# A change to a kernel

A Trainium2 kernel in raw Bass. Each change is traced through the code before it is run; then its result is given, and at the end why.

## The inputs

The reference program's inputs, by name, type and shape:

~~~text
x: float32 [4, 256, 256]
ctx_1024: float32 [4, 256, 128]
g_xattn: float32 [2]
g_ffn: float32 [2]
L0_xattn_Wq: float32 [128, 128]
L0_xattn_bq: float32 [128]
L0_xattn_Wk: float32 [128, 128]
L0_xattn_bk: float32 [128]
L0_ffn_gate_w: float32 [1408, 256]
L0_ffn_down_w: float32 [256, 704]
L0_ffn_gate_norm_w: float32 [256]
L0_ffn_down_norm_w: float32 [704]
L1_xattn_Wq: float32 [256, 2048]
L1_xattn_Wk: float32 [128, 2048]
L1_xattn_Wv: float32 [128, 2048]
L1_xattn_Wo: float32 [2048, 256]
L1_xattn_gq: float32 [128]
L1_xattn_gk: float32 [128]
L1_ffn_gate_w: float32 [64, 256]
L1_ffn_gu_w: float32 [64, 128, 256]
L1_ffn_dp_w: float32 [64, 256, 64]
L1_ffn_sh_gate_w: float32 [64, 256]
L1_ffn_sh_up_w: float32 [64, 256]
L1_ffn_sh_down_w: float32 [256, 64]
L1_ffn_sh_gate1_w: float32 [1, 256]
~~~

## The kernel

This version passes the check below. Parts that the changes do not touch are left out, as marked.

~~~python
from contextlib import ExitStack
import concourse.bass as bass
from concourse import mybir
F32 = mybir.dt.float32
F32R = mybir.dt.float32r
BF16 = mybir.dt.bfloat16
ALU = mybir.AluOpType
ACT = mybir.ActivationFunctionType
AX = mybir.AxisListType
P = 128
BATCH, SEQ, HID, CDIM = 4, 256, 256, 128
TOK = BATCH * SEQ
TILES = TOK // P
KH = HID // P
INTER = 704
HALF = INTER // 2
KI = 6
TAIL = INTER - 5 * P
HEADS, D = 16, 128
PAIRS = HEADS // 2
GROUPS = PAIRS * BATCH
EXPERTS, TOPK, EI = 64, 8, 64
EPAIRS = EXPERTS // 2
LOGC = 66
EPS = 1e-5
MAGIC = 12582912.0
LOWEST = -3.0e38
EARLY = 4
def flamingo_kernel(nc, x_tok, ctx_tok, ctxT, qk0, bias0, gains, gate_wT, down_wT, down_tail,
                    norm_g1, norm_g2, gqk, head_qk, head_vo, router_w, expert_w, shared_w,
                    shared_down, outT, w_rows):
    with ExitStack() as ctx:
        def sb(name, shape, dt=F32):
            return ctx.enter_context(nc.sbuf_tensor(name, shape, dt))
        def sem(name):
            return ctx.enter_context(nc.semaphore(name))
        bank = [ctx.enter_context(nc.psum_tensor(f"bank{i}", [P, 512], F32)) for i in range(8)]
# ... lines 38 to 40 left out
        ident = sb("ident", [P, P])
        ident_b = sb("ident_b", [P, P], BF16)
# ... lines 43 to 45 left out
        minus_magic = sb("minus_magic", [P, 1])
# ... lines 47 to 55 left out
        mv = sb("mv", [P, TILES, 2])
        vare = sb("vare", [P, TILES])
        rstd = sb("rstd", [P, TILES])
# ... lines 59 to 109 left out
        pool_const = sem("pool_const")
        v_const, g_ctx = sem("v_const"), sem("g_ctx")
        a_ctx, a_tg = sem("a_ctx"), sem("a_tg")
        v_link = sem("v_link")
        link_n = [0]
        def link(dve, ins):
            link_n[0] += 1
# ... lines 117 to 124 stand in the diff
        def sf(name, shape, dt=F32):
            return bctx.enter_context(nc.sbuf_tensor(name, shape, dt))
        ctxT_raw = sf("ctxT_raw", [P, TOK])
        ctx_raw = sf("ctx_raw", [P, TILES, CDIM])
        wqk0 = sf("wqk0", [P, 2, D])
        g1 = sf("g1", [P, HID])
        g2 = sf("g2", [P, INTER])
        xT = sf("xT", [P, KH, TOK])
        gate_raw = sf("gate_raw", [P, KH, 2 * INTER])
        down_raw = sf("down_raw", [P, KI, HID])
# ... lines 135 to 145 stand in the diff
        silu_g, h_raw = hs[:, 0:2, :], hs[:, 2:4, :]
        flat = w2[:, :, :].rearrange("p i n -> p (i n)")
        qkA = flat[:, 0:2 * TOK].rearrange("p (i n) -> p i n", i=2)
# ... lines 149 to 157 stand in the diff
            return cctx.enter_context(nc.sbuf_tensor(name, shape, dt))
        back_hi = sc("back_hi", [P, PAIRS - EARLY, 768], F32R)
        back_lo = sc("back_lo", [P, PAIRS - EARLY, 768], F32R)
        m_hi, m_lo = sc("m_hi", [P, PAIRS, 2, HID], F32R), sc("m_lo", [P, PAIRS, 2, HID], F32R)
        qh, ql = sc("qh", [P, 2, 2, SEQ], F32R), sc("ql", [P, 2, 2, SEQ], F32R)
        kh, kl = sc("kh", [P, 2, 2, SEQ], F32R), sc("kl", [P, 2, 2, SEQ], F32R)
        q_raw = sc("q_raw", [P, 2, 2, 2, D])
        k_raw = sc("k_raw", [P, 2, 2, 2, D])
        k_sq = sc("k_sq", [P, 2, 2, D])
        att = sc("att", [P, 2, 2, 2, SEQ])
        attT_hi = sc("attT_hi", [P, 2, 2, SEQ], F32R)
        attT_lo = sc("attT_lo", [P, 2, 2, SEQ], F32R)
        o_hi, o_lo = sc("o_hi", [P, 2, SEQ], F32R), sc("o_lo", [P, 2, SEQ], F32R)
        cctx.close()
        t_S, t_T, t_O, t_Y, t_Q, t_K, t_TQ, t_TK, t_M = (sem(n) for n in (
            "t_S", "t_T", "t_O", "t_Y", "t_Q", "t_K", "t_TQ", "t_TK", "t_M"))
        a_exp, a_Thi, a_rawQ, a_sqQ, a_rawK, a_hiQ, a_hiK, a_Ohi, a_Mhi, a_Whi = (sem(n) for n in (
            "a_exp", "a_Thi", "a_rawQ", "a_sqQ", "a_rawK", "a_hiQ", "a_hiK", "a_Ohi", "a_Mhi", "a_Whi"))
        v_max, v_shift_c, v_Tlo, v_Y, v_inv, v_Qlo, v_Klo, v_sqK, v_mk, v_mq, v_Olo, v_Mlo, v_gk = (
            sem(n) for n in ("v_max", "v_shift_c", "v_Tlo", "v_Y", "v_inv", "v_Qlo", "v_Klo", "v_sqK", "v_mk",
                             "v_mq", "v_Olo", "v_Mlo", "v_gk"))
        g_rk, g_rq, g_kn, g_att, g_Wlo = sem("g_rk"), sem("g_rq"), sem("g_kn"), sem("g_att"), sem("g_Wlo")
        dctx = ExitStack()
        def sd(name, shape, dt=F32):
            return dctx.enter_context(nc.sbuf_tensor(name, shape, dt))
        gate_s = sd("gate_s", [P, 2, 512])
        prod = sd("prod", [P, 2, 512])
        inter = sd("inter", [P, 2, 512])
        inter_hi, inter_lo = sd("inter_hi", [P, 2, 512], F32R), sd("inter_lo", [P, 2, 512], F32R)
        w_all = sd("w_all", [P, 4, 512])
        e_more = sd("e_more", [P, 768])
        s_hi, s_lo = sd("s_hi", [P, 2, KH, EI], F32R), sd("s_lo", [P, 2, KH, EI], F32R)
        sdn_hi, sdn_lo = sd("sdn_hi", [EI, HID], F32R), sd("sdn_lo", [EI, HID], F32R)
        xT_end = sd("xT_end", [P, KH, TOK])
        final = sd("final", [P, 2, 2, 512])
        dctx.close()
        t_log, v_log, v_shift, a_wexp, v_wt, t_xT, a_xT, g_rw, a_rw, g_Elo = (sem(n) for n in (
            "t_log", "v_log", "v_shift", "a_wexp", "v_wt", "t_xT", "a_xT", "g_rw", "a_rw", "g_Elo"))
        t_wk, a_wk, l_wrows = sem("t_wk"), sem("a_wk"), sem("l_wrows")
        l_wall = [sem(f"l_wall{i}") for i in range(4)]
        t_G, t_U, t_W, t_D, t_F, a_silu, a_Ihi, a_Ehi, v_mul1, v_mul2, v_Ilo, v_Elo, v_out = (sem(n) for n in (
# ... lines 199 to 202 left out
        SBK, TBK, OBK, YBK, QBK, KBK = [0, 1], [2, 3], 4, 5, 6, 7
# ... lines 204 to 220 left out
        def _(sp):
# ... lines 222 to 240 left out
            def load_qk(p):
                sp.wait_ge(g_Wlo, p - 1)
                sp.dma_start(raw[:, p % 2, :], head_qk[p]).then_inc(l_hqk[p % 2], 16)
            def load_vo(p):
                sp.wait_ge(t_M, p)
                sp.dma_start(wvo_raw[:, :], head_vo[p]).then_inc(l_hvo, 16)
            for p in range(2, EARLY + 2):
                load_qk(p)
            for p in range(1, EARLY - 1):
                load_vo(p)
                load_qk(p + EARLY + 1)
            for p in range(EARLY - 1, PAIRS):
                load_vo(p)
            for q in range(2):
                sp.wait_ge(g_Wlo, PAIRS - 1 + q)
                sp.dma_start(e_raw(q), expert_w[q]).then_inc(l_exp[q], 16)
            def spread_rows(r, e, t):
                for h in range(2):
                    row = w_rows[bass.ds(e * 2 + h, 1), t * 512:(t + 1) * 512].rearrange("a n -> (a n)")
                    sp.dma_start(w_all[h * EI:(h + 1) * EI, r, :],
# ... lines 261 to 311 left out
        def _(pool):
# ... lines 313 to 319 left out
            def power(k, src, dst, n):
                pool.wait_ge(v_pow, k + 1)
                pool.tensor_tensor(dst, src, minus_half[:, 0:n], ALU.pow).then_inc(g_pow, 1)
            def low_w(p):
                pool.wait_ge(a_Whi, p + 1)
                pool.tensor_tensor(w_lo(p), raw[:, p % 2, :], f(w_hi(p)), ALU.subtract).then_inc(g_Wlo, 1)
# ... lines 326 to 337 left out
            low_w(3)
            pool.wait_ge(l_g2, 16)
            for i in range(TILES):
                pool.wait_ge(v_h1, 2 * i + 2)
                pool.tensor_tensor(w2[:, i, :], h_raw[:, i % 2, :], g2[:, :], ALU.mult).then_inc(g_w2, 1)
# ... lines 343 to 349 stand in the diff
                pool.tensor_tensor(rk[:, :], msq[:, 4:8], minus_half[:, 0:4], ALU.pow).then_inc(g_rk, 1)
                pool.wait_ge(g_rk, n + 1)
                k = k_raw[:, n % 2, :, :, :].rearrange("p t h d -> p (t h) d")
                pool.tensor_tensor(k, k, rk[:, :].unsqueeze(2).broadcast_to([P, 4, D]),
                                   ALU.mult).then_inc(g_kn, 1)
# ... lines 355 to 358 left out
            def normalise_att(n, h):
                pool.wait_ge(v_inv, n * 2 + h + 1)
                a = att[:, n % 2, h, :, :]
# ... lines 362 to 373 stand in the diff
            for g in range(GROUPS):
                n = g + 4
                if n - 1 < GROUPS:
                    rms_k(n - 1)
                if g + 1 < GROUPS:
                    for h in range(2):
                        normalise_att(g + 1, h)
                if n - 1 < GROUPS:
                    rms_q(n - 1)
                if g + EARLY + 1 < PAIRS:
                    low_w(g + EARLY + 1)
                if g == 9:
# ... lines 386 to 405 stand in the diff
                                          u[:, 2 * j + t, k * P:(k + 1) * P], ident[:, :])
                mm.then_inc(t_u, 1)
# ... lines 408 to 461 left out
            pe.wait_ge(a_abs, 3)
# ... lines 463 to 474 stand in the diff
                pe.wait_ge(a_gw, 1)
                if i >= 1:
                    pe.wait_ge(a_s1, i)
                for c in range(4):
                    if c == 2 and i >= 1:
                        pe.wait_ge(v_h1, 2 * i)
                    for k in range(KH):
                        mm = pe.matmul(bank[c][:, 0:HALF], qT[:, i % 2, k, :],
                                       gate_t[:, k, c * HALF:(c + 1) * HALF], start=k == 0, stop=k == KH - 1)
# ... lines 484 to 514 stand in the diff
                return split_mm(pe, out, lhs_hi[:, c:c + P], lhs_lo[:, c:c + P], w_hi(p)[:, w0:w0 + 256],
                                w_lo(p)[:, w0:w0 + 256], k == 0, last)
            def proj_q(n, bk=QBK, fresh=False):
                b, p = n // PAIRS, n % PAIRS
# ... lines 519 to 530 left out
            def proj_k(n, bk=KBK, fresh=False):
# ... lines 532 to 540 left out
            def turn_q(n, bk=QBK):
                pe.wait_ge(a_rawQ, n + 1)
                for h in range(2):
                    for t in range(2):
                        mm = pe.transpose(bank4(bk)[:, h, t * P:(t + 1) * P], q_raw[:, n % 2, t, h, :],
                                          ident[:, :])
                mm.then_inc(t_TQ, 1)
            def turn_k(n, bk=KBK):
                pe.wait_ge(g_kn, n + 1)
                for h in range(2):
                    for t in range(2):
                        mm = pe.transpose(bank4(bk)[:, h, t * P:(t + 1) * P], k_raw[:, n % 2, t, h, :],
                                          ident[:, :])
                mm.then_inc(t_TK, 1)
            def scores(n):
# ... lines 556 to 595 left out
            def fuse_vo(p, bk=KBK):
                pe.wait_ge(l_hvo, p * 16 + 16)
                for h in range(2):
                    mm = pe.matmul(bank4(bk)[:, h, :], wvo_raw[:, h * P:(h + 1) * P],
                                   wvo_raw[:, 256 + h * 256:512 + h * 256], start=True, stop=True)
                mm.then_inc(t_M, 1)
# ... lines 602 to 633 left out
            def experts_down(par, slot, t, s, start=False):
                pe.wait_ge(v_Ilo, s + 1)
                for hb in range(2):
                    c = 512 + hb * P
# ... lines 638 to 682 stand in the diff
                    scores(g + 1)
                if g + 2 < GROUPS:
                    pe.wait_ge(a_sqQ, 4 * min(n, GROUPS))
                    turn_q(g + 2)
                pe.wait_ge(a_rawK, min(n, GROUPS))
# ... lines 688 to 801 left out
        def _(act):
            def copy_rows(first, j, bk):
                act.wait_ge(t_u, first * 4 + j + 1)
                dst = xnT_hi if first else xT
                act.activation(dst[:, :, j * 256:(j + 1) * 256], bank4(bk), ACT.Copy).then_inc(
                    a_u if first else c_u, 1)
# ... lines 808 to 810 left out
            for i in range(2):
                for h in range(2):
                    act.wait_ge(t_qkA, 2 * i + h + 1)
                    act.activation(qkA[:, i, h * 512:(h + 1) * 512], bank[2 * i + h][:, :], ACT.Identity,
                                   bias=bqk[:, i:i + 1]).then_inc(a_qkA, 1)
# ... lines 816 to 826 left out
            def split_w(p):
                act.wait_ge(l_hqk[p % 2], (p // 2) * 16 + 16)
                act.activation(w_hi(p), raw[:, p % 2, :], ACT.Copy).then_inc(a_Whi, 1)
# ... lines 830 to 854 left out
            act.activation(hs[0:TAIL, 0, 0:HID], down_raw[0:TAIL, 5, :], ACT.Abs,
                           accum_out=absum[0:TAIL, 2:3]).then_inc(a_abs, 1)
            act.wait_ge(l_ctx, 16)
            act.activation(ctx_hi[:, :, :], ctx_raw[:, :, :], ACT.Copy).then_inc(a_ctx, 1)
            act.wait_ge(pool_const, 5)
            act.wait_ge(v_gr, 1)
            act.activation(gate_t[:, :, :], gate_raw[:, :, :], ACT.Identity, bias=minus_magic[:, 0:1]).then_inc(a_gw, 1)
            split_w(2)
            split_w(3)
            act.activation(spare[:, :], tg[:, 0:1], ACT.Silu)
            def copy_q1(i):
                act.wait_ge(t_q1, i + 1)
# ... lines 867 to 873 stand in the diff
                if i + 1 < TILES:
                    copy_q1(i + 1)
                act.wait_ge(t_y1, i + 1)
                if i >= 2:
                    act.wait_ge(v_h1, 2 * (i - 1))
# ... lines 879 to 882 left out
                if i >= 1:
                    act.wait_ge(v_h1, 2 * i)
                    act.activation(junk[:, :], h_raw[:, (i - 1) % 2, :], ACT.Square,
                                   accum_out=sumh[:, i - 1:i]).then_inc(a_h1, 1)
                    act.wait_ge(a_h1, i)
            act.wait_ge(v_dr, 1)
            act.activation(down_t[0:TAIL, 5, :], down_raw[0:TAIL, 5, :], ACT.Identity,
                           bias=minus_magic[0:TAIL, 0:1])
            act.activation(down_t[:, 0:5, :], down_raw[:, 0:5, :], ACT.Identity,
                           bias=minus_magic[:, 0:1]).then_inc(a_dw, 1)
# ... lines 893 to 903 stand in the diff
                act.activation(q_raw[:, n % 2, :, :, :].rearrange("p t h d -> p (t h d)"), bank[bk][:, :],
                               ACT.Copy).then_inc(a_rawQ, 1)
            def square_q(n, bk=QBK):
                act.wait_ge(a_rawQ, n + 1)
                wait(act, v_mq, n - 1)
                for c in range(4):
                    sq = bank[bk][:, c * D:(c + 1) * D]
                    act.activation(sq, sq, ACT.Square,
                                   accum_out=ssq[:, n % 2, c:c + 1]).then_inc(a_sqQ, 1)
            def raw_k(n, bk=KBK):
                act.wait_ge(t_K, n + 1)
                wait(act, t_TK, n - 1)
                act.activation(k_raw[:, n % 2, :, :, :].rearrange("p t h d -> p (t h d)"), bank[bk][:, :],
                               ACT.Copy).then_inc(a_rawK, 1)
            def high_q(n, bk=QBK):
                act.wait_ge(t_TQ, n + 1)
                wait(act, t_S, n * 2 - 2)
                act.activation(qh[:, :, n % 2, :], bank4(bk), ACT.Copy).then_inc(a_hiQ, 1)
            def high_k(n, bk=KBK):
                act.wait_ge(t_TK, n + 1)
                wait(act, t_S, n * 2 - 2)
                act.activation(kh[:, :, n % 2, :], bank4(bk), ACT.Copy, scale=gk[:, 0:1]).then_inc(a_hiK, 1)
            def exps(n, h):
                act.wait_ge(v_shift_c, n + 1)
                wait(act, t_T, n * 2 - 2)
                for t in range(2):
                    act.activation(att[:, n % 2, h, t, :], bank4(SBK[h])[:, t, :], ACT.Exp,
                                   bias=shift[:, n % 2, h, t:t + 1], scale=rq[:, n % 4, t * 2 + h:t * 2 + h + 1],
                                   accum_out=rowsum[:, n % 2, h, t:t + 1]).then_inc(a_exp, 1)
            def high_m(p, bk=KBK):
                act.wait_ge(t_M, p + 1)
                act.activation(m_hi[:, p, :, :], bank4(bk), ACT.Copy, scale=tg[:, 1:2]).then_inc(a_Mhi, 1)
# ... lines 936 to 946 left out
            def split_e(q):
                act.wait_ge(l_exp[q % 4], (q // 4) * 16 + 16)
                act.activation(e_hi[:, q % 4, :], e_raw(q % 4), ACT.Copy).then_inc(a_Ehi, 1)
            def silu(slot, s, rows=P):
                act.wait_ge(t_G, s + 1)
                wait(act, v_mul1, s - 1)
                act.activation(gate_s[0:rows, slot, :], bank[GB][0:rows, :], ACT.Silu).then_inc(a_silu, 1)
# ... lines 954 to 996 stand in the diff
                    high_q(g + 2)
                if g + 1 < PAIRS:
                    high_m(g + 1)
                if g in (19, 20):
                    copy_rows(2, g - 19, KBK)
# ... lines 1002 to 1022 left out
                wait(act, t_Y, g * 2)
                act.activation(o_hi[:, :, :], bank4(OBK), ACT.Copy).then_inc(a_Ohi, 1)
                if n < GROUPS:
                    raw_k(n)
                if g + EARLY + 1 < PAIRS:
                    split_w(g + EARLY + 1)
                if g == 8:
                    act.wait_ge(l_router, 16)
                    act.activation(r_hi[:, :, :], r_raw[:, :, :], ACT.Copy).then_inc(a_rw, 1)
                if g == 23:
                    weight_exps(0)
# ... lines 1034 to 1094 left out
            silu(1, 2 * EPAIRS + 1, EI)
            act.wait_ge(t_D, 2 * EPAIRS - 1)
# ... lines 1097 to 1105 stand in the diff
                link(dve, ins)
                for i in range(i0, i1):
                    ins = dve.bn_aggr(mv[:, i, :], stats[:, i, :])
                link(dve, ins)
            def ask_rstd(i0, i1):
                dve.tensor_scalar(vare[:, i0:i1], mv[:, i0:i1, 1], EPS, None, ALU.add).then_inc(v_pow, 1)
            def normalise(i0, i1):
                for i in range(i0, i1):
                    dve.tensor_scalar(u[:, i, :], x[:, i, :], mv[:, i, 0:1], rstd[:, i:i + 1], ALU.subtract,
                                      ALU.mult).then_inc(v_u, 1)
            def low_rows(first, j, bk):
                dve.wait_ge(a_u, (first - 1) * 4 + j + 1)
                c = slice(j * 256, (j + 1) * 256)
                dve.tensor_tensor(xnT_lo[:, :, c], bank4(bk), f(xnT_hi[:, :, c]),
                                  ALU.subtract).then_inc(c_u, 1)
# ... lines 1121 to 1124 left out
            dve.tensor_copy(ident_b[:, :], ident[:, :]).then_inc(v_const, 1)
            dve.tensor_copy(ones_r[:, :], ones[:, 0:EI]).then_inc(v_const, 1)
            def max_A(b):
                dve.wait_ge(t_eA, b + 1)
# ... lines 1129 to 1135 stand in the diff
            normalise(4, TILES)
            def norm_A(b):
# ... lines 1138 to 1172 left out
            T = tinyB
            dve.tensor_scalar(T[:, 0, :], mv[:, :, 1], 1.0 + EPS, EPS * EPS, ALU.mult, ALU.add).then_inc(v_pow, 1)
            dve.wait_ge(l_g1, 16)
            for i in range(TILES):
                ins = dve.scalar_tensor_tensor(w1[:, i, :], x[:, i, :], mv[:, i, 0:1], g1[:, :], ALU.subtract,
# ... lines 1178 to 1196 stand in the diff
                dve.tensor_reduce(amax2[:, i:i + 1], w2[:, i, :], AX.X, ALU.max,
                                  apply_absolute_value=True).then_inc(v_amax, 1)
            def scale_up(i):
                dve.tensor_scalar(w2[:, i, :], w2[:, i, :], T[:, 2, i:i + 1], MAGIC, ALU.mult,
                                  ALU.add).then_inc(v_r2, 1)
            def ask_rms2(i0, i1):
                dve.wait_ge(a_h1, i1)
                dve.tensor_scalar(T[:, 5, i0:i1], sumh[:, i0:i1], 1.0 / INTER, EPS, ALU.mult, ALU.add).then_inc(v_pow, 1)
# ... lines 1205 to 1211 stand in the diff
                link(dve, dve.scalar_tensor_tensor(T[:, 2, c], T[:, 7, c], 127.0, T[:, 6, c], ALU.mult, ALU.mult))
                link(dve, dve.tensor_scalar(T[:, 5, c], T[:, 3, c], 1.0 / 127.0, wsc[:, 1:2], ALU.mult, ALU.mult))
                link(dve, dve.tensor_scalar(T[:, 7, c], T[:, 5, c], tg[:, 2:3], None, ALU.mult))
            for i in range(TILES):
# ... lines 1216 to 1223 left out
                if i >= 2:
                    dve.wait_ge(a_h1, i - 1)
                    dve.wait_ge(g_w2, i - 1)
                for c in range(2):
                    cs = slice(c * HALF, (c + 1) * HALF)
                    dve.scalar_tensor_tensor(h_raw[:, i % 2, cs], bank[2 + c][:, 0:HALF], T[:, 4, i:i + 1],
                                             silu_g[:, i % 2, cs], ALU.mult, ALU.mult).then_inc(v_h1, 1)
# ... lines 1231 to 1241 stand in the diff
            dve.tensor_scalar(gk[:, :], gqk_raw[:, 0:1], gqk_raw[:, 1:2], float(D) ** -0.5, ALU.mult,
# ... lines 1243 to 1272 stand in the diff
                                  ALU.subtract).then_inc(v_Qlo, 1)
            def low_k(n, bk=KBK):
                dve.wait_ge(a_hiK, n + 1)
                dve.scalar_tensor_tensor(kl[:, :, n % 2, :], bank4(bk), gk[:, 0:1], f(kh[:, :, n % 2, :]), ALU.mult,
                                         ALU.subtract).then_inc(v_Klo, 1)
            def mean_k(n):
                dve.wait_ge(a_rawK, n + 1)
# ... lines 1280 to 1293 left out
            def row_max(n, h):
                dve.wait_ge(t_S, n * 2 + h + 1)
                wait(dve, a_exp, n * 4 - 4)
                dve.tensor_reduce(rowmax[:, n % 2, h, :], bank4(SBK[h]), AX.X, ALU.max,
                                  negate=True).then_inc(v_max, 1)
            def row_shift(n):
                dve.wait_ge(v_max, n * 2 + 2)
                dve.wait_ge(g_rq, n + 1)
                dve.tensor_tensor(shift[:, n % 2, :, :], rowmax[:, n % 2, :, :],
                                  rq[:, n % 4, :].rearrange("p (t h) -> p h t", t=2), ALU.mult).then_inc(v_shift_c, 1)
# ... lines 1304 to 1317 left out
            def low_m(p, bk=KBK):
                dve.wait_ge(a_Mhi, p + 1)
                dve.scalar_tensor_tensor(m_lo[:, p, :, :], bank4(bk), tg[:, 1:2], f(m_hi[:, p, :, :]), ALU.mult,
                                         ALU.subtract).then_inc(v_Mlo, 1)
# ... lines 1322 to 1360 left out
            def times_shared(slot, s, t):
# ... lines 1362 to 1364 left out
                dve.tensor_tensor(inter[0:EI, slot, :], prod[0:EI, slot, :], bank[2][0:EI, :],
                                  ALU.mult).then_inc(v_mul2, 1)
            def times_loaded(slot, s, par, turn):
# ... lines 1368 to 1370 left out
                dve.tensor_tensor(inter[:, slot, :], prod[:, slot, :], w_all[:, par, :], ALU.mult).then_inc(v_mul2, 1)
            def low_inter(slot, s, rows=P):
# ... lines 1373 to 1400 stand in the diff
                    row_max(g + 1, 0)
# ... lines 1402 to 1425 left out
                if g % PAIRS == 0 and g:
                    add_output(g // PAIRS - 1)
                if g == 17:
                    dve.wait_ge(v_Y, 2)
# ... lines 1430 to 1436 stand in the diff
                if g == 24:
# ... lines 1438 to 1460 left out
            def finish(t):
                for hb in range(2):
                    dve.wait_ge(t_F, 2 * t + hb + 1)
                    dve.scalar_tensor_tensor(final[:, hb, t, :], bank[ACC[hb][t]][:, :], tg[:, 3:4],
                                             xT_end[:, hb, t * 512:(t + 1) * 512], ALU.mult, ALU.add).then_inc(v_out, 1)
            for q in range(2, 16):
                step(q, q % 2, q, q + 2, q // 4)
                if q == 2:
                    tile_stats(4, 6)
                if q == 3:
# ... lines 1471 to 1477 stand in the diff
                if q in (6, 7):
                    low_rows(2, q - 4, TBK[q - 6])
# ... lines 1480 to 1558 left out
~~~

## The check

Each version is built for the chip and then run in the instruction-level simulator with its race detector on. The run must end, and the outputs must be finite and agree with the reference within bounds. A version can fail by a data race, a semaphore race, a deadlock, NaN or inf, wrong values, a read of memory that it has not written, or a refusal by the build. The simulator fills memory that was never written with NaN and refuses most reads of bytes that still belong to an earlier tile.

## Change 1, to the kernel above

~~~diff
--- before.py
+++ after.py
@@ -117,8 +117,7 @@
             ins.then_inc(v_link, 1)
             dve.wait_ge(v_link, link_n[0])
         v_pow, g_pow = sem("v_pow"), sem("g_pow")
-        pow_n = [0]
-        v_u, t_u, a_u, c_u = sem("v_u"), sem("t_u"), sem("a_u"), sem("c_u")
+        v_u, g_u, t_u, a_u, c_u = sem("v_u"), sem("g_u"), sem("t_u"), sem("a_u"), sem("c_u")
         t_qkA, a_qkA, t_eA, v_mA, a_eA, v_nA, t_aA, a_aA, t_oA, v_xA = (sem(n) for n in (
             "t_qkA", "a_qkA", "t_eA", "v_mA", "a_eA", "v_nA", "t_aA", "a_aA", "t_oA", "v_xA"))
         bctx = ExitStack()
@@ -135,11 +134,9 @@
         gate_t = sf("gate_t", [P, KH, 2 * INTER], BF16)
         down_t = sf("down_t", [P, KI, HID], BF16)
         w1 = sf("w1", [P, TILES, HID])
-        q1 = sf("q1", [P, TILES, HID], BF16)
         qT = sf("qT", [P, 2, KH, P], BF16)
         hs = sf("hs", [P, 4, INTER])
         w2 = sf("w2", [P, TILES, INTER])
-        q2 = sf("q2", [P, 2, INTER], BF16)
         hT = sf("hT", [P, 2, KI, P], BF16)
         junk = sf("junk", [P, INTER])
         bctx.close()
@@ -149,9 +146,9 @@
         attA = flat[:, 2 * TOK:4 * TOK].rearrange("p (b m n) -> p b m n", b=BATCH, m=2)
         attT_A = flat[:, 4 * TOK:5 * TOK].rearrange("p (s j n) -> p s j n", s=2, j=2)
         a_abs, t_abs, a_gw, a_dw = sem("a_abs"), sem("t_abs"), sem("a_gw"), sem("a_dw")
-        v_q1, t_q1, a_q1, t_y1, t_z1, a_s1, v_h1, a_h1 = (sem(n) for n in (
-            "v_q1", "t_q1", "a_q1", "t_y1", "t_z1", "a_s1", "v_h1", "a_h1"))
-        v_r2, a_r2, t_q2, a_q2, t_y2, v_xB = (sem(n) for n in ("v_r2", "a_r2", "t_q2", "a_q2", "t_y2", "v_xB"))
+        t_q1, a_q1, t_y1, t_z1, a_s1, v_h1, a_h1 = (sem(n) for n in (
+            "t_q1", "a_q1", "t_y1", "t_z1", "a_s1", "v_h1", "a_h1"))
+        v_r2, t_q2, a_q2, t_y2, v_xB = (sem(n) for n in ("v_r2", "t_q2", "a_q2", "t_y2", "v_xB"))
         v_gr, v_dr, v_r1, v_amax, g_w2, v_abs = (sem(n) for n in ("v_gr", "v_dr", "v_r1", "v_amax", "g_w2", "v_abs"))
         cctx = ExitStack()
         def sc(name, shape, dt=F32):
@@ -343,7 +340,11 @@
                 if i == 4:
                     power(2, tinyB[:, 5, 0:4], tinyB[:, 6, 0:4], 4)
             power(3, tinyB[:, 5, 4:8], tinyB[:, 6, 4:8], 4)
-            power(4, vare[:, 0:2], rstd[:, 0:2], 2)
+            def normalise(i0, k):
+                pool.wait_ge(g_pow, k + 1)
+                for i in range(i0, i0 + 2):
+                    pool.tensor_scalar(u[:, i, :], x[:, i, :], mv[:, i, 0:1], rstd[:, i:i + 1], ALU.subtract,
+                                       ALU.mult).then_inc(g_u, 1)
             def rms_k(n):
                 pool.wait_ge(v_mk, n + 1)
                 wait(pool, g_kn, n)
@@ -362,12 +363,19 @@
                 pool.tensor_tensor(a, a, rowinv[:, n % 2, h, :].unsqueeze(2).broadcast_to([P, 2, SEQ]),
                                    ALU.mult).then_inc(g_att, 1)
             rms_k(0)
+            rms_k(1)
+            power(4, vare[:, 0:2], rstd[:, 0:2], 2)
+            normalise(0, 4)
             low_w(EARLY)
-            power(5, vare[:, 2:8], rstd[:, 2:8], 6)
-            rms_k(1)
+            power(5, vare[:, 2:4], rstd[:, 2:4], 2)
+            normalise(2, 5)
             rms_q(0)
             rms_k(2)
+            power(6, vare[:, 4:6], rstd[:, 4:6], 2)
+            normalise(4, 6)
             rms_q(1)
+            power(7, vare[:, 6:8], rstd[:, 6:8], 2)
+            normalise(6, 7)
             normalise_att(0, 0)
             normalise_att(0, 1)
             rms_q(2)
@@ -386,20 +394,20 @@
                     pool.wait_ge(a_rw, 1)
                     pool.tensor_tensor(r_lo[:, :, :], r_raw[:, :, :], f(r_hi[:, :, :]), ALU.subtract).then_inc(g_rw, 1)
                 if g == 17:
-                    power(6, vare[:, 0:4], rstd[:, 0:4], 4)
+                    power(8, vare[:, 0:4], rstd[:, 0:4], 4)
                 if g in (27, 28):
                     q = g - 27
                     pool.wait_ge(a_Ehi, q + 1)
                     pool.tensor_tensor(e_lo[:, q, :], e_raw(q), f(e_hi[:, q, :]),
                                        ALU.subtract).then_inc(g_Elo, 1)
-            power(7, vare[:, 4:8], rstd[:, 4:8], 4)
+            power(9, vare[:, 4:8], rstd[:, 4:8], 4)
             pool.wait_ge(a_rw, 3)
             pool.tensor_tensor(s_lo[:, :, :, :], s_raw[:, :, :, :], f(s_hi[:, :, :, :]), ALU.subtract).then_inc(g_rw, 1)
             pool.tensor_tensor(sdn_lo[:, :], sdn_raw[:, :], f(sdn_hi[:, :]), ALU.subtract).then_inc(g_rw, 1)
         @block.tensor
         def _(pe):
             def turn_rows(first, j, bk):
-                pe.wait_ge(v_u, first * 8 + 2 * j + 2)
+                pe.wait_ge(*((v_u, 2 * j + 2), (g_u, 2 * j + 2), (v_u, 8 + 2 * j + 2))[first])
                 for k in range(KH):
                     for t in range(2):
                         mm = pe.transpose(bank4(bk)[:, k, t * P:(t + 1) * P],
@@ -463,12 +471,12 @@
             pe.wait_ge(v_xA, 4)
             sum_abs([(P, 1), (TAIL, 2)], 1)
             def turn_q1(i):
-                pe.wait_ge(v_q1, i + 1)
+                pe.wait_ge(v_r1, i + 1)
                 if i >= 2:
                     pe.wait_ge(a_q1, i - 1)
-                bk = bank[4 + i % 2][:, :].bitcast(BF16)
                 for k in range(KH):
-                    mm = pe.transpose(bk[:, k * P:(k + 1) * P], q1[:, i, k * P:(k + 1) * P], ident_b[:, :])
+                    mm = pe.transpose(bank[4 + i % 2][:, k * P:(k + 1) * P], w1[:, i, k * P:(k + 1) * P],
+                                      ident[:, :])
                 mm.then_inc(t_q1, 1)
             def gate_up(i):
                 pe.wait_ge(a_q1, i + 1)
@@ -484,31 +492,29 @@
                     if c == 1:
                         mm.then_inc(t_y1, 1)
                 mm.then_inc(t_z1, 1)
-            pe.wait_ge(v_const, 2)
             turn_q1(0)
             for i in range(TILES):
                 if i + 1 < TILES:
                     turn_q1(i + 1)
                 gate_up(i)
             def turn_q2(i):
-                pe.wait_ge(a_r2, i + 1)
-                if i >= 2:
-                    pe.wait_ge(a_q2, i - 1)
-                bk = bank[6 + i % 2][:, :].bitcast(BF16)
-                for k in range(KI):
-                    n = P if k < 5 else TAIL
-                    mm = pe.transpose(bk[0:n, k * P:(k + 1) * P], q2[:, i % 2, k * P:k * P + n], ident_b[:, :])
-                mm.then_inc(t_q2, 1)
-            def down(i):
-                pe.wait_ge(a_q2, i + 1)
-                pe.wait_ge(a_dw, 1)
+                pe.wait_ge(v_r2, i + 1)
                 if i >= 2:
                     pe.wait_ge(v_xB, i - 1)
                 else:
                     pe.wait_ge(a_q1, TILES)
                 for k in range(KI):
                     n = P if k < 5 else TAIL
-                    mm = pe.matmul(bank[4 + i % 2][:, 0:HID], hT[0:n, i % 2, k, :], down_t[0:n, k, :],
+                    bk, c = (4, k) if k < 4 else (2, k - 4)
+                    mm = pe.transpose(bank[bk + i % 2][0:n, c * P:(c + 1) * P], w2[:, i, k * P:k * P + n],
+                                      ident[:, :])
+                mm.then_inc(t_q2, 1)
+            def down(i):
+                pe.wait_ge(a_q2, i + 1)
+                pe.wait_ge(a_dw, 1)
+                for k in range(KI):
+                    n = P if k < 5 else TAIL
+                    mm = pe.matmul(bank[2 + i % 2][:, HID:2 * HID], hT[0:n, i % 2, k, :], down_t[0:n, k, :],
                                    start=k == 0, stop=k == KI - 1)
                 mm.then_inc(t_y2, 1)
             def project(out, lhs_hi, lhs_lo, c, p, w0, k, last):
@@ -638,45 +644,53 @@
                     mm = split_mm(pe, bank[ACC[hb][t]][:, :], e_hi[:, par, c:c + P], e_lo[:, par, c:c + P],
                                   inter_hi[:, slot, :], inter_lo[:, slot, :], start, False)
                 mm.then_inc(t_D, 1)
+            pe.wait_ge(g_ctx, 1)
+            pe.wait_ge(v_abs, 2)
+            proj_k(0, 7, True)
+            proj_k(1, 6, True)
+            pe.wait_ge(a_s1, TILES)
+            fuse_vo(0, 1)
             turn_q2(0)
-            for i in range(TILES):
-                if i + 1 < TILES:
-                    turn_q2(i + 1)
-                down(i)
-                if i == 4:
-                    pe.wait_ge(g_ctx, 1)
-                    proj_k(0, 0, True)
-                if i == 5:
-                    proj_k(1, 1, True)
-                if i == 6:
-                    turn_rows(1, 0, 2)
-            fuse_vo(0, 3)
-            pe.wait_ge(a_q2, TILES - 1)
-            proj_q(0, 6, True)
-            turn_k(0, 2)
+            turn_q2(1)
+            proj_k(2, 0, True)
+            down(0)
+            turn_k(0, 7)
+            down(1)
+            turn_q2(2)
+            turn_k(1, 6)
+            down(2)
+            turn_q2(3)
+            pe.wait_ge(v_Mlo, 1)
+            turn_rows(1, 0, 1)
+            down(3)
+            turn_q2(4)
+            pe.wait_ge(a_rawK, 3)
+            proj_q(0, 0, True)
+            pe.wait_ge(v_Klo, 1)
+            proj_q(1, 7, True)
+            down(4)
+            proj_k(3, 1, True)
+            turn_q2(5)
+            pe.wait_ge(a_sqQ, 4)
+            turn_q(0, 0)
+            pe.wait_ge(v_Klo, 2)
+            proj_q(2, 6, True)
+            down(5)
+            turn_q2(6)
+            pe.wait_ge(a_sqQ, 8)
+            turn_q(1, 7)
+            down(6)
+            turn_q2(7)
+            pe.wait_ge(a_rawK, 4)
+            scores(0)
+            pe.wait_ge(v_Qlo, 2)
+            proj_q(3, 7, True)
+            down(7)
+            pe.wait_ge(a_q2, TILES)
+            turn_rows(1, 1, 4)
+            turn_rows(1, 2, 5)
             pe.wait_ge(v_xB, TILES)
-            proj_k(2, 5, True)
-            proj_q(1, 4, True)
-            pe.wait_ge(v_Mlo, 1)
-            turn_k(1, 3)
-            pe.wait_ge(a_sqQ, 4)
-            turn_q(0, 6)
-            pe.wait_ge(a_q2, TILES)
-            proj_k(3, 7, True)
-            pe.wait_ge(a_rawK, 1)
-            proj_q(2, 0, True)
-            pe.wait_ge(v_Qlo, 1)
-            turn_q(1, 6)
-            pe.wait_ge(a_rawK, 2)
-            proj_q(3, 1, True)
-            pe.wait_ge(v_Klo, 1)
-            turn_rows(1, 1, 2)
-            pe.wait_ge(a_sqQ, 16)
-            scores(0)
-            pe.wait_ge(v_Klo, 2)
-            turn_rows(1, 2, 3)
-            pe.wait_ge(a_rawK, 3)
-            turn_rows(1, 3, 5)
+            turn_rows(1, 3, 2)
             for g in range(GROUPS):
                 n = g + 4
                 if g + 1 < GROUPS:
@@ -867,7 +881,7 @@
                 if i >= 2:
                     act.wait_ge(t_z1, i - 1)
                 act.activation(qT[:, i % 2, :, :].rearrange("p k n -> p (k n)"),
-                               bank[4 + i % 2][:, :].bitcast(BF16)[:, 0:HID], ACT.Copy).then_inc(a_q1, 1)
+                               bank[4 + i % 2][:, 0:HID], ACT.Identity, bias=minus_magic[:, 0:1]).then_inc(a_q1, 1)
             act.wait_ge(a_abs, 3)
             copy_q1(0)
             for i in range(TILES):
@@ -893,11 +907,14 @@
             act.wait_ge(v_h1, 2 * TILES)
             act.activation(junk[:, :], h_raw[:, 1, :], ACT.Square,
                            accum_out=sumh[:, TILES - 1:TILES]).then_inc(a_h1, 1)
-            def round_q2(i):
-                act.wait_ge(v_r2, i + 1)
+            def copy_q2(i):
+                act.wait_ge(t_q2, i + 1)
                 if i >= 2:
-                    act.wait_ge(t_q2, i - 1)
-                act.activation(q2[:, i % 2, :], w2[:, i, :], ACT.Identity, bias=minus_magic[:, 0:1]).then_inc(a_r2, 1)
+                    act.wait_ge(t_y2, i - 1)
+                act.activation(hT[:, i % 2, 0:4, :].rearrange("p k n -> p (k n)"), bank[4 + i % 2][:, :],
+                               ACT.Identity, bias=minus_magic[:, 0:1])
+                act.activation(hT[:, i % 2, 4:6, :].rearrange("p k n -> p (k n)"), bank[2 + i % 2][:, 0:2 * P],
+                               ACT.Identity, bias=minus_magic[:, 0:1]).then_inc(a_q2, 1)
             def raw_q(n, bk=QBK):
                 act.wait_ge(t_Q, n + 1)
                 wait(act, t_TQ, n - 1)
@@ -954,43 +971,39 @@
             def high_inter(slot, s, rows=P):
                 act.wait_ge(v_mul2, s + 1)
                 act.activation(inter_hi[0:rows, slot, :], inter[0:rows, slot, :], ACT.Copy).then_inc(a_Ihi, 1)
-            round_q2(0)
-            for i in range(TILES):
-                if i + 1 < TILES:
-                    round_q2(i + 1)
-                act.wait_ge(t_q2, i + 1)
-                if i >= 2:
-                    act.wait_ge(t_y2, i - 1)
-                bk = bank[6 + i % 2][:, :].bitcast(BF16)
-                act.activation(hT[:, i % 2, 0:5, :].rearrange("p k n -> p (k n)"), bk[:, 0:5 * P], ACT.Copy)
-                act.activation(hT[0:TAIL, i % 2, 5, :], bk[0:TAIL, 5 * P:6 * P], ACT.Copy).then_inc(a_q2, 1)
-                if i == 6:
-                    raw_k(0, 0)
-            raw_k(1, 1)
-            split_w(EARLY)
             act.activation(spare[:, :], tg[:, 0:1], ACT.Exp)
-            copy_rows(1, 0, 2)
-            high_m(0, 3)
-            raw_q(0, 6)
-            square_q(0, 6)
-            raw_k(2, 5)
-            raw_q(1, 4)
+            raw_k(0, 7)
+            copy_q2(0)
+            raw_k(1, 6)
+            copy_q2(1)
+            high_m(0, 1)
             act.wait_ge(v_gk, 1)
-            high_k(0, 2)
-            square_q(1, 4)
-            high_q(0, 6)
-            raw_k(3, 7)
-            raw_q(2, 0)
-            high_k(1, 3)
-            square_q(2, 0)
-            high_q(1, 6)
-            raw_q(3, 1)
-            square_q(3, 1)
-            copy_rows(1, 1, 2)
+            high_k(0, 7)
+            copy_q2(2)
+            raw_k(2, 0)
+            high_k(1, 6)
+            copy_rows(1, 0, 1)
+            copy_q2(3)
+            raw_q(0, 0)
+            square_q(0, 0)
+            copy_q2(4)
+            raw_k(3, 1)
+            raw_q(1, 7)
+            square_q(1, 7)
+            high_q(0, 0)
+            copy_q2(5)
+            raw_q(2, 6)
+            copy_q2(6)
+            high_q(1, 7)
+            square_q(2, 6)
+            copy_q2(7)
             for h in range(2):
                 exps(0, h)
-            copy_rows(1, 2, 3)
-            copy_rows(1, 3, 5)
+            raw_q(3, 7)
+            square_q(3, 7)
+            copy_rows(1, 1, 4)
+            copy_rows(1, 2, 5)
+            copy_rows(1, 3, 2)
             for g in range(GROUPS):
                 n = g + 4
                 if g + 2 < GROUPS:
@@ -1097,9 +1110,8 @@
             high_inter(1, 2 * EPAIRS + 1, EI)
         @block.vector
         def _(dve):
-            def ask_pow():
-                pow_n[0] += 1
-                dve.wait_ge(g_pow, pow_n[0])
+            def ask_pow(k):
+                dve.wait_ge(g_pow, k + 1)
             def tile_stats(i0, i1):
                 for i in range(i0, i1):
                     ins = dve.bn_stats(stats[:, i, :], x[:, i, :])
@@ -1129,7 +1141,7 @@
                 dve.tensor_reduce(nmA[:, b, :], bank4(b), AX.X, ALU.max, negate=True).then_inc(v_mA, 1)
             max_A(0)
             max_A(1)
-            ask_pow()
+            ask_pow(0)
             normalise(0, 4)
             max_A(2)
             max_A(3)
@@ -1178,19 +1190,15 @@
                                                ALU.mult)
             link(dve, ins)
             link(dve, dve.tensor_reduce(T[:, 3, :], w1[:, :, :], AX.X, ALU.max, apply_absolute_value=True))
-            ask_pow()
+            ask_pow(1)
             link(dve, dve.tensor_tensor(T[:, 5, :], T[:, 3, :], T[:, 1, :], ALU.mult))
             link(dve, dve.tensor_scalar(T[:, 6, :], T[:, 5, :], EPS, None, ALU.max))
             link(dve, dve.reciprocal(T[:, 7, :], T[:, 6, :]))
             link(dve, dve.scalar_tensor_tensor(T[:, 3, :], T[:, 7, :], 127.0, T[:, 1, :], ALU.mult, ALU.mult))
             dve.tensor_scalar(T[:, 4, :], T[:, 6, :], 1.0 / 127.0, wsc[:, 0:1], ALU.mult, ALU.mult)
-            for i in range(TILES + 1):
-                if i < TILES:
-                    dve.tensor_scalar(w1[:, i, :], w1[:, i, :], T[:, 3, i:i + 1], MAGIC, ALU.mult,
-                                      ALU.add).then_inc(v_r1, 1)
-                if i:
-                    dve.wait_ge(v_r1, i)
-                    dve.tensor_scalar(q1[:, i - 1, :], w1[:, i - 1, :], MAGIC, None, ALU.subtract).then_inc(v_q1, 1)
+            for i in range(TILES):
+                dve.tensor_scalar(w1[:, i, :], w1[:, i, :], T[:, 3, i:i + 1], MAGIC, ALU.mult,
+                                  ALU.add).then_inc(v_r1, 1)
             weight_scale(1, INTER * HID)
             def absmax(i):
                 dve.wait_ge(g_w2, i + 1)
@@ -1205,7 +1213,7 @@
             def scales2(i0, i1):
                 c = slice(i0, i1)
                 dve.wait_ge(v_amax, i1)
-                ask_pow()
+                ask_pow(2 + i0 // 4)
                 link(dve, dve.tensor_tensor(T[:, 2, c], T[:, 6, c], amax2[:, c], ALU.mult))
                 link(dve, dve.tensor_scalar(T[:, 3, c], T[:, 2, c], EPS, None, ALU.max))
                 link(dve, dve.reciprocal(T[:, 7, c], T[:, 3, c]))
@@ -1231,11 +1239,11 @@
                 if i == TILES - 1:
                     scales2(0, 4)
                     scale_up(0)
+                    scale_up(1)
                 if i:
                     absmax(i - 1)
                 if i == 4:
                     ask_rms2(0, 4)
-            scale_up(1)
             absmax(TILES - 1)
             ask_rms2(4, 8)
             dve.wait_ge(l_gqk, 16)
@@ -1243,30 +1251,14 @@
                               ALU.mult).then_inc(v_gk, 1)
             def add_down(i):
                 dve.wait_ge(t_y2, i + 1)
-                dve.scalar_tensor_tensor(x[:, i, :], bank[4 + i % 2][:, 0:HID], T[:, 7, i:i + 1], x[:, i, :],
+                dve.scalar_tensor_tensor(x[:, i, :], bank[2 + i % 2][:, HID:2 * HID], T[:, 7, i:i + 1], x[:, i, :],
                                          ALU.mult, ALU.add).then_inc(v_xB, 1)
-            for i in range(TILES + 2):
-                if i == 2:
-                    scales2(4, 8)
-                if i + 2 < TILES:
-                    scale_up(i + 2)
-                if i >= 2:
-                    add_down(i - 2)
-                if i == 4:
-                    dve.wait_ge(v_xB, 2)
-                    tile_stats(0, 2)
-                    ask_rstd(0, 2)
-                if i == 6:
-                    ask_pow()
-                    normalise(0, 2)
-                    dve.wait_ge(v_xB, 4)
-                    tile_stats(2, 4)
-                if i == 8:
-                    dve.wait_ge(v_xB, 6)
-                    tile_stats(4, 6)
-            dve.wait_ge(v_xB, TILES)
-            tile_stats(6, TILES)
-            ask_rstd(2, TILES)
+            def add_stats(j):
+                add_down(2 * j)
+                add_down(2 * j + 1)
+                dve.wait_ge(v_xB, 2 * j + 2)
+                tile_stats(2 * j, 2 * j + 2)
+                ask_rstd(2 * j, 2 * j + 2)
             def low_q(n, bk=QBK):
                 dve.wait_ge(a_hiQ, n + 1)
                 dve.tensor_tensor(ql[:, :, n % 2, :], bank4(bk), f(qh[:, :, n % 2, :]),
@@ -1373,28 +1365,37 @@
                 dve.wait_ge(a_Ihi, s + 1)
                 dve.tensor_tensor(inter_lo[0:rows, slot, :], inter[0:rows, slot, :], f(inter_hi[0:rows, slot, :]),
                                   ALU.subtract).then_inc(v_Ilo, 1)
-            low_rows(1, 0, 2)
-            low_m(0, 3)
+            scale_up(2)
             mean_k(0)
+            scale_up(3)
+            add_stats(0)
             mean_k(1)
-            ask_pow()
-            normalise(2, TILES)
+            scales2(4, 8)
+            scale_up(4)
+            low_m(0, 1)
+            low_k(0, 7)
+            scale_up(5)
+            add_stats(1)
+            low_k(1, 6)
+            low_rows(1, 0, 1)
+            scale_up(6)
+            mean_k(2)
             mean_q(0)
-            mean_k(2)
-            low_k(0, 2)
+            scale_up(7)
+            low_q(0, 0)
             mean_q(1)
-            low_q(0, 6)
-            low_k(1, 3)
+            add_stats(2)
+            low_q(1, 7)
+            row_max(0, 0)
+            row_max(0, 1)
+            row_shift(0)
+            add_stats(3)
             mean_q(2)
-            low_q(1, 6)
-            for h in range(2):
-                row_max(0, h)
-            row_shift(0)
-            low_rows(1, 1, 2)
             for h in range(2):
                 row_inverse(0, h)
-            low_rows(1, 2, 3)
-            low_rows(1, 3, 5)
+            low_rows(1, 1, 4)
+            low_rows(1, 2, 5)
+            low_rows(1, 3, 2)
             for g in range(GROUPS):
                 n = g + 4
                 if g + 1 < GROUPS:
@@ -1430,7 +1431,7 @@
                     tile_stats(0, 4)
                     ask_rstd(0, 4)
                 if g == 18:
-                    ask_pow()
+                    ask_pow(8)
                     normalise(0, 4)
                 if g == 21:
                     choose(0)
@@ -1471,7 +1472,7 @@
                     tile_stats(6, TILES)
                     ask_rstd(4, TILES)
                 if q == 4:
-                    ask_pow()
+                    ask_pow(9)
                     normalise(4, 6)
                 if q == 5:
                     normalise(6, TILES)
~~~

### Trace

1. Hunks in order.
- Semaphores: `pow_n` goes, `g_u` is new.
- SBUF: `q1` (4096 B per partition) and `q2` (2816 B) go, so `qT`, `hs`, `w2`, `hT` and `junk` move down.
- `v_q1` and `a_r2` go.
- Pool: `normalise` becomes a Pool `tensor_scalar` into `u`, incrementing `g_u`; the powers are renumbered 4 to 9; `rms_k(1)` moves forward.
- PE: `turn_rows` picks its semaphore by `first`. `turn_q1` and `turn_q2` transpose fp32 `w1` and `w2`. `turn_q2` writes banks 4/5 and columns 0:256 of banks 2/3; `down` writes columns 256:512 of banks 2/3. The wait on `v_const` goes. The prologue interleaves `proj_k`, `fuse_vo`, `turn_k`, `proj_q` and `scores` with `turn_q2` and `down`.
- ACT: `copy_q1` and `copy_q2` subtract the magic number. `raw_k(0, 7)` now precedes `copy_q2(0)`.
- DVE: `ask_pow(k)`, `add_stats(j)`, and `scale_up(2..7)` mixed with `mean_k`, `low_k` and others.

2. Power counts. The requests on `v_pow` are statistics (0), T (1), `ask_rms2` (2, 3), four `ask_rstd` from `add_stats` (4 to 7), g 17 (8) and q 3 (9). `power(k)` waits for `v_pow` k+1, and `ask_pow(k)` waits for `g_pow` k+1. `scales2(4, 8)` gives 2 + 4//4 = 3. The numbers agree.

3. `g_u` and `v_u`. Pass 1 waits for `g_u` 2j+2, and Pool adds two per call. Pass 2 waits for `v_u` 8+2j+2; DVE adds 8 in pass 0 and the next 8 in pass 2. The last is 16, which is reached. Pool's reads of `x` and `mv` follow `v_pow`, sent after `dve.wait_ge(v_xB, 2*j+2)` and the links. Closed.

4. Number path. `w1` after `scale_up` style rounding is MAGIC plus an integer in fp32. An fp32 transpose into an fp32 bank, then Identity with bias `minus_magic`, gives the integer, which bf16 holds up to 127. The operands have the form of `turn_q`'s. `act.wait_ge(pool_const, 5)` stands before the first such bias. Closed.

5. Are rows 64..127 of the k = 5 block written? `copy_q2` reads `bank[2 + i % 2][:, 0:2 * P]` on all partitions, while the transpose for k = 5 writes rows 0:64 only. `gate_up` wrote columns 0:352 of banks 2 and 3 on all rows, so the bytes are old but written. `down` reads `hT[0:n, ...]` with n = 64. Closed.

6. Banks 2/3. `turn_q2(i)` waits for `v_xB` i-1, so `add_down(i-2)` has read. `down(i)` waits for `a_q2` i+1, so ACT has read. For i = 2: `v_xB` 1, bank 2, `add_down(0)`. For i = 7: `v_xB` 6, bank 3, `add_down(5)`. For i = 0 the last DVE read of bank 3 stands just before `scale_up(0)` on the same queue. Banks 4/5 are released by `a_q1` 8, then by `down(i-2)`. Closed for the banks.

7. `raw_k(0, 7)` writes `k_raw` before any `w2` tile is copied. Do `k_raw` and `w2` share bytes? `bctx.close()` runs before `cctx` opens, with no allocation between, so both start at one base. After the change, in bytes per partition:
- `ctxT_raw` 4096, `ctx_raw` 8192, `wqk0` 9216, `g1` 10240, `g2` 13056, `xT` 21248, `gate_raw` 32512, `down_raw` 38656, `gate_t` 44288, `down_t` 47360, `w1` 55552, `qT` 56576, `hs` 67840, `w2` 90368, `hT` 93440, `junk` 96256 (ends).
- `w2` tile i starts at 67840 + 2816·i. Tile 3 is [76288, 79104), tile 4 is [79104, 81920), tile 5 is [81920, 84736).
The second set, ends: `back_hi` 12288, `back_lo` 24576, `m_hi` 40960, `m_lo` 57344, `qh` 61440, `ql` 65536, `kh` 69632, `kl` 73728, `q_raw` 77824, `k_raw` 81920, `k_sq` 83968, `att` 92160.
So `k_raw` slot 0 is [77824, 79872), over tiles 3 and 4; slot 1 is [79872, 81920), over tile 4; `k_sq` lies over tile 5.

8. Was that harmless before? Earlier, ACT ran `raw_k(0, 0)` only at i == 6, after `round_q2(7)` had been issued, and old `w2` began at 71936, so slot 0 met tiles 2 and 3, already consumed. The new order lacks that.

9. Following slot 0. ACT: `raw_k(0, 7)` after the square of `h_raw[:, 1]`, so `absmax(3)`, run in trip 4, is already past. DVE: `scale_up(2)`, then `mean_k(0)`, which waits for `a_rawK` 1, then `scale_up(3)`. By then the part [77824, 79104) of tile 3 holds key data, and `scale_up(3)` reads it and writes it back scaled with MAGIC added.

10. Who else touches those bytes then? Pool `rms_k(0)` waits for `v_mk` 1, which `mean_k(0)` sends, then runs `pool.tensor_tensor(k, k, rk...)` on slot 0. `scale_up(3)` follows `mean_k(0)` on DVE with no wait for `g_kn`. Nothing in the printed lines orders the DVE write against the Pool read and write of the same bytes. The separate engines are ordered by semaphores alone, as the Trainium skill's "Trainium Architecture — The Big Picture" says. This is a race.

11. More of the same kind. `raw_k(2, 0)` on ACT rewrites slot 0 after `copy_q2(2)` with waits on `t_K` 3 and `t_TK` 1; PE's `turn_q2(3)` reads tile 3 and comes after `proj_k(2, 0)` and `turn_k(0, 7)`, whose increments satisfy those waits, so it is unordered too. `scale_up(4)` comes after `mean_k(1)` and hits slot 1 beside Pool's `rms_k(1)`. `mean_k` writing `k_sq` damages tile 5 on DVE itself.

12. The other overlaps. `kh` and `kl` reach tiles 0 and 1 only after `turn_q2(1)`; `q_raw` slot 0 meets tile 2 after `copy_q2(3)`; `att` is written after `copy_q2(7)`. These close, and only `k_raw` and `k_sq` come too early.

13. Weighing. No printed wait can deadlock by the counts taken, and no operand form stands out as illegal. The values of tiles 3 to 5 would be wrong in any order, yet the unordered DVE and Pool accesses to `k_raw` slot 0 come first, in the prologue, and the race detector is on. The forecast is a data race between `scale_up(3)` and `rms_k(0)`, with wrong values behind it.

Verdict before the run: it fails with a data race (chance of passing: 7 in 100).

### Result

The version read memory that it had not written, or went out of bounds.

~~~text
RuntimeError: Attempt to read data for sbuf tensor w2 (id: 81) accessed memory that's potentially conflicting with
  - k_raw (line 155, 
~~~

## Trying a fix

Steps 7 and 9 found it: line 155, `k_raw`, overlaps `w2` tiles 3 and 4, which `scale_up(3)` still reads; the message is cut after line 155. Early K tensors must avoid live `w2` and `hT`. Separately, deleted `split_w(EARLY)` leaves Pool's `low_w(EARLY)` waiting; it returns.

~~~diff
--- before.py
+++ after.py
@@ -134,10 +134,10 @@
         gate_t = sf("gate_t", [P, KH, 2 * INTER], BF16)
         down_t = sf("down_t", [P, KI, HID], BF16)
+        hT = sf("hT", [P, 2, KI, P], BF16)
         w1 = sf("w1", [P, TILES, HID])
         qT = sf("qT", [P, 2, KH, P], BF16)
         hs = sf("hs", [P, 4, INTER])
+        junk = sf("junk", [P, INTER])
         w2 = sf("w2", [P, TILES, INTER])
-        hT = sf("hT", [P, 2, KI, P], BF16)
-        junk = sf("junk", [P, INTER])
         bctx.close()
         silu_g, h_raw = hs[:, 0:2, :], hs[:, 2:4, :]
@@ -157,9 +157,9 @@
         back_lo = sc("back_lo", [P, PAIRS - EARLY, 768], F32R)
         m_hi, m_lo = sc("m_hi", [P, PAIRS, 2, HID], F32R), sc("m_lo", [P, PAIRS, 2, HID], F32R)
+        k_raw = sc("k_raw", [P, 2, 2, 2, D])
+        kh, kl = sc("kh", [P, 2, 2, SEQ], F32R), sc("kl", [P, 2, 2, SEQ], F32R)
+        k_sq = sc("k_sq", [P, 2, 2, D])
         qh, ql = sc("qh", [P, 2, 2, SEQ], F32R), sc("ql", [P, 2, 2, SEQ], F32R)
-        kh, kl = sc("kh", [P, 2, 2, SEQ], F32R), sc("kl", [P, 2, 2, SEQ], F32R)
         q_raw = sc("q_raw", [P, 2, 2, 2, D])
-        k_raw = sc("k_raw", [P, 2, 2, 2, D])
-        k_sq = sc("k_sq", [P, 2, 2, D])
         att = sc("att", [P, 2, 2, 2, SEQ])
         attT_hi = sc("attT_hi", [P, 2, 2, SEQ], F32R)
@@ -978,4 +978,5 @@
             copy_q2(1)
             high_m(0, 1)
+            split_w(EARLY)
             act.wait_ge(v_gk, 1)
             high_k(0, 7)
~~~

`w2` becomes [73728, 96256). `k_raw`, `kh`, `kl` and `k_sq` fill [57344, 71680), over `w1`, `qT`, `hs` and `junk`, already released. Of `w2`, `qh`, `ql` and `q_raw` meet only tiles already copied; `hT` moves to [47360, 50432). Both totals stay unchanged, and `split_w(EARLY)` completes the count five on `a_Whi`. Left-out waits, chiefly `proj_q` on the low rows before `proj_k(3, 1)` reuses bank 1, remain the risk. A pass is somewhat likelier than not. Chance of passing: 66 in 100.

The patched version passed the check.

The pass confirms the new addresses together with the returned `split_w(EARLY)`; no run tested either alone, and the patched version was not run on a chip. The patch cures the fault and gives up nothing of the change. The cause is loose on one point: `scale_up(3)` reads tile 3 only. That `a_Whi` reaches five rests on splits 0 and 1 in left-out lines, and the `proj_q` wait is likewise a guess.

## Why change 1 failed

The deciding rule is the check's own: most reads through the old name, made after another tensor has been written over the same bytes, are refused even where a wait orders the two accesses. Before the change, `raw_k(0, 0)` stood after `round_q2(7)`, so the shared bytes had been consumed. The second rule is that a wait needs every increment it counts to be reachable without it.

A chip would be harmed (not run): by the code's own order, tile 3 is already overwritten when it is scaled.

The trace in hindsight. Steps 7 and 9 found the overlap and the read. Step 13 then ranked wrongly: "the unordered DVE and Pool accesses to `k_raw` slot 0 come first". Step 9's read is ordered after `raw_k(0, 7)` by `a_rawK`, so it is refused unless the race with `rms_k(0)`, which is real in the code, is met first.

Step 8 misplaces the old slot 0: with `w2` at 71936 it lay wholly in tile 2, [77568, 80384). The protection it names holds.

Step 12 is incomplete: `kl` ends at 73728, so its last 256 bytes, in slot 1, also meet tile 2. They are written by `low_k(1, 6)`, which follows `turn_k(1, 6)` and so `turn_q2(2)`, so this overlap closes too.

Step 13's "No printed wait can deadlock" is also false. Pool's `low_w(EARLY)` waits for `a_Whi` 5, and without `split_w(EARLY)` the next printed split is in trip g = 0, behind `exps(0, h)`. That needs `row_shift(0)`, which needs `g_rq` 1 from `rms_q(0)`, queued behind `low_w(EARLY)`. No step visited this cycle. No run showed it by itself; the patched version restores the split and passes.

To carry over. When prologue work moves ahead of the last reads of a buffer whose bytes it shares, compute both layouts. If a wait orders the overwrite before a later read of the old name, of a kind that the check refuses, forecast the refused read ahead of a race on those bytes that is met only after it. For each deleted call, check that every wait counting its increment can still be met.
